# A change to a kernel

A Trainium2 kernel in raw Bass. Each change is traced through the code before it is run; then its result is given, and at the end why.

## The inputs

From the reference program:

~~~python
kernel_name = 'mk_recurrent_d1_jaxref_r4_6749d9'
~~~

The reference program's inputs, by name, type and shape:

~~~text
L0_attn_x: float32 [8, 512, 512]
L0_attn_Wq: float32 [512, 512]
L0_attn_bq: float32 [512]
L0_attn_Wk: float32 [512, 512]
L0_attn_bk: float32 [512]
L0_attn_Wv: float32 [512, 512]
L0_attn_bv: float32 [512]
L0_attn_Wo: float32 [512, 512]
L0_attn_bo: float32 [512]
L0_ffn_SU_ug: float32 [512]
L0_ffn_SU_dp: float32 [2048]
L0_ffn_Wscale_ug: float32 [4096]
L0_ffn_Wscale_dp: float32 [512]
L0_ffn_W_up: float32 [2048, 512]
L0_ffn_W_gate: float32 [2048, 512]
L0_ffn_W_down: float32 [512, 2048]
~~~

## The kernel

This version passes the check below. Parts that the changes do not touch are left out, as marked.

~~~python
from contextlib import ExitStack
import concourse.bass as bass
from concourse import mybir
F32 = mybir.dt.float32
F16 = mybir.dt.float16
BF16 = mybir.dt.bfloat16
I32 = mybir.dt.int32
ALU = mybir.AluOpType
ACT = mybir.ActivationFunctionType
AX_X = mybir.AxisListType.X
REDUCE_MAX = bass.bass_isa.ReduceOp.max
P = 128
CHUNKS, T, D = 8, 512, 512
F = 2048
HEAD_DIM = D // 16
KB = D // P
TB = T // P
NI = F // P
EPS = 1e-5
PAIRS = CHUNKS // 2
FP = NI // 2
QKV_GROUPS = 6
GROUPS = QKV_GROUPS + 2 * FP
LOADS = GROUPS + 2 * (KB + 1)
RING = (1, 2, 3, 4, 0)
X_SCALE = 256.0
TOP, TOP_SUM = 14, 12
TINY, TINY_ROOT = 27, 77
TINY_SQUARE = 2.0 ** -100
EXPONENT = 0x7F800000
ROOT_BITS = 127 << 22
INVERSE_ROOT_BITS, NEWTON_STEPS = 0x5F3759DF, 3
MARGIN = 1.02
BK, BV, BQ, SU_UG, SU_DP, WS_GATE, WS_UP = 0, 4, 8, 12, 16, 32, 48
VECS = 64
K, V, Q, O = range(4)
IS_GATE, IS_UP = 3, 4
GATE, UP = 0, 1
HI, LO = 0, 1
B11, B21, B22, T1, T2, T3, T4 = range(7)
B12 = T1
PLAIN_B = ((B11, B12), (B21, B22))
S1, S2, S3, S4, A11, A12, A22 = range(7)
P1, P6, P7, P4, P5, P3, P2 = range(7)
FACTORS = ((A11, B11), (S2, T2), (S3, T3), (A22, T4), (S1, T1), (S4, B22), (A12, B21))
CHAIN_BANKS, LEFT_BANKS, RIGHT_BANKS = (0, 1), (2, 3), (4, 5)
FIRST_BLOCKS = ((0, B11), (0, B21), (1, B11), (1, B21), (0, B12), (0, B22), (1, B12), (1, B22))
FIRST_CHUNKS = (0, 1)
FIRST_TOKENS = {B11: 0, B21: 1, B12: 2, B22: 3}
ROW_OF, CHUNK_OF = (0, 1, 1, 0), (0, 1, 0, 1)
TILE_OF = tuple(2 * r + c for r, c in zip(ROW_OF, CHUNK_OF))
C11, C22, C21, C12 = range(4)
PLAIN_BANKS = (0, 1, 2, 3)
FOLD_BANK, DOWN_FOLD_BANK, NORM_BANK = (4, 5), (6, 7), 7
D_BANK = (7, 0, 1, 2)
R_BANK = (3, 4, 5, 6)
QUADS = (0, 2, 1, 3)
DOWN_FROM, DOWN_EVERY = 20, 16
SCALE_DOWN_AT, FOLD_DOWN_AT, TAKE_DOWN_AT = 4, (7, 9, 11, 13), (9, 11, 13, 14)
DOWN_HIGH_AT, DOWN_LOW_AT = 14, 15
S_TILES = (2, 6, 10) + tuple(4 * g + 1 for g in range(17, 21))
S_EARLY = len(S_TILES)
S_RING = S_EARLY + 5
S_LATE_FROM = 5
STATS_AT = (16, 18)
S_OWN = 3
FLY_AT = {9: (0, 0), 10: (0, 1)}
FOLD_HIGH_AT, FOLD_LOW_AT = {(14, 0): 0, (15, 1): 0}, {(15, 0): 0, (17, 1): 0}
for _i in range(1, FP):
    FLY_AT[8 * _i + 8], FLY_AT[8 * _i + 9] = (_i, 0), (_i, 1)
    FOLD_HIGH_AT[8 * _i + 11, 0], FOLD_HIGH_AT[8 * _i + 15, 1] = _i, _i
    FOLD_LOW_AT[8 * _i + 13, 0], FOLD_LOW_AT[8 * _i + 16, 1] = _i, _i
EARLY_STORES = (3, 5)
def kind_of(g):
    return g % 3 if g < QKV_GROUPS else IS_GATE + (g - QKV_GROUPS) % 2
ON_ACT = (K, Q, IS_GATE)
def tiles_before(p, g):
    return 4 * (p * sum(kind_of(j) in ON_ACT for j in range(GROUPS)) + sum(kind_of(j) in ON_ACT for j in range(g)))
def nth(p, g):
    return GROUPS * (p - 1) + g
def group_order(g):
    if g == 0:
        return [(0, P1), (0, P2), (0, P6), (0, P5), (0, P7), (1, P1)]
    head = [(g - 1, P4), (g, P6), (g - 1, P3), (g, P2), (g, P7)]
    if g < GROUPS - 1:
        return head + [(g + 1, P1), (g, P5)]
    return head + [(g, P5), (g, P4), (g, P3)]
ORDER = [at for g in range(GROUPS) for at in group_order(g)]
def products_to(p, g, m):
    return len(ORDER) * (p - 1) + ORDER.index((g, m)) + 1
def down_of(n):
    e, at = divmod(n - DOWN_FROM, DOWN_EVERY)
    return (e, at) if 0 <= e < KB else (None, None)
def late_sums(g):
    n = S_RING + g - S_LATE_FROM
    return n if S_RING <= n < GROUPS else None
def slot_of(p, n):
    return RING[(LOADS * (p - 1) + n) % len(RING)]
def loads_into(p, n):
    return (4 if slot_of(p, n) in (3, 4) else 0) + (LOADS * (p - 1) + n) // len(RING) + 1
def build(nc, x, x_t, wk_t, wv_t, wq_t, wo_t, ug_t, down_t, vecs, rows, ident_in, hada_in, signs_in, out):
    scr_g = nc.dram_tensor("scr_g", (GROUPS, P, 4096), F16, kind="Internal").ap()
    scr_f = nc.dram_tensor("scr_f", (2 * FP, P, 1024), F32, kind="Internal").ap()
    scr_d = nc.dram_tensor("scr_d", (KB, P, KB, 1024), F16, kind="Internal").ap()
    scr_m = nc.dram_tensor("scr_m", (2, 2 * TB, P), F32, kind="Internal").ap()
    scr_o = nc.dram_tensor("scr_o", (P, 4096), F16, kind="Internal").ap()
    with ExitStack() as ctx_stack:
        def sb(name, shape, dt=F32):
            return ctx_stack.enter_context(nc.sbuf_tensor(name, shape, dt))
        def sem(name):
            return ctx_stack.enter_context(nc.semaphore(name))
        h_all = sb("h_all", [P, FP * 2048])
        raw_ug = h_all[:, :].rearrange("p (i m k n) -> p i m k n", i=FP, m=2, k=KB)
        h_late = h_all[:, 2048 * (FP - 2):].bitcast(F16)
        h = h_all[:, :].bitcast(F16).rearrange("p (i t s n) -> p i t s n", i=FP, t=4, s=2)
        ring = sb("ring", [P, 5, 4096], F16)
        xops = sb("xops", [P, 2, 2, 7, 512], F16)
        work = sb("work", [P, 14, 512])
        x_ln, t_sums = work[:, 0:8, :], work[:, 8:12, :]
        spread = work[:, 8:12, :].rearrange("p (m c) n -> p m c n", m=2)
        ctx = sb("ctx", [P, 9, 512])
        x_res = sb("x_res", [P, TB, 512])
        gate_g = sb("gate_g", [P, 2, 512])
        s_f = sb("s_f", [P, 2, 512])
        row = sb("row", [P, 2, D])
        bo_row, ws_row = row[:, 0, :], row[:, 1, :]
        ident, hada = sb("ident", [P, P]), sb("hada", [P, P])
        signs = sb("signs", [P, P], F16)
        vec = sb("vec", [P, VECS])
        raw_attn = [ctx[:, 0:4, :], ctx[:, 5:9, :], x_res[:, :, :]]
        raw_o = x_res[:, :, :]
        fly = x_res[:, :, :].rearrange("p a n -> p (a n)").rearrange("p (m a b n) -> p m a b n", m=2, a=2, b=2)
        down_squares = x_res[:, 0:2, :].bitcast(BF16).rearrange("p a n -> p (a n)").rearrange("p (r n) -> p r n", r=KB)
        def attn_unkept():
            return ring[:, 4, 0:2048].bitcast(BF16)
        def squares(i):
            return (s_f if i % 2 == 0 else gate_g)[:, :, :].rearrange("p a n -> p (a n)").bitcast(BF16)
        def stats_in(t):
            return (s_f if t < 2 else gate_g)[:, t % 2, :]
        def stage(q):
            return (s_f if q % 4 < 2 else gate_g)[:, q % 2, :]
        amax = sb("amax", [P, 12])
        amax_all = sb("amax_all", [P, 12])
        M_SU, M_GATE, M_UP, M_COEF, M_DOWN = 4, 5, 6, 7, 8
        norms = sb("norms", [P, 2 * NI])
        minus_half = sb("minus_half", [P, 2 * TB])
        ones = sb("ones", [P, 1], BF16)
        pw = sb("pw", [P, NI])
        s_attn, i_attn = sb("s_attn", [P, 4]), sb("i_attn", [P, 4])
        bv_in = sb("bv_in", [P, KB])
        s_ugw, i_ugw = sb("s_ugw", [P, 4]), sb("i_ugw", [P, 4])
        s_ug, s_w, i_ug, i_w = s_ugw[:, 0:2], s_ugw[:, 2:4], i_ugw[:, 0:2], i_ugw[:, 2:4]
        su_out = sb("su_out", [P, 2, KB])
        su2, bound = sb("su2", [P, 1]), sb("bound", [P, NI])
        s_h, i_h = sb("s_h", [P, NI]), sb("i_h", [P, NI])
        gate_out, up_out = sb("gate_out", [P, NI]), sb("up_out", [P, NI])
        coef_down = sb("coef_down", [P, NI])
        coef_e = sb("coef_e", [P, NI])
        s_d, i_d = sb("s_d", [P, KB]), sb("i_d", [P, KB])
        stats = sb("stats", [P, 2 * TB, 6])
        mean_var = sb("mean_var", [P, 2 * TB, 2])
        var_eps, rstd = sb("var_eps", [P, 2 * TB]), sb("rstd", [P, 2 * TB])
        newton = sb("newton", [P, 2 * TB])
        mean_root = sb("mean_root", [P, 2, 2 * TB])
        ctx_max, ctx_max_all = sb("ctx_max", [P, 9]), sb("ctx_max_all", [P, 1])
        s_c, i_c = sb("s_c", [P, 1]), sb("i_c", [P, 1])
        o_in, o_out = sb("o_in", [P, 1]), sb("o_out", [P, 1])
        bank = [ctx_stack.enter_context(nc.psum_tensor(f"bank{i}", [P, 512], F32)) for i in range(8)]
        ident_loaded, vec_loaded, hada_loaded = sem("ident_loaded"), sem("vec_loaded"), sem("hada_loaded")
        rows_loaded = sem("rows_loaded")
        x_first_loaded = [sem(f"x_first_loaded{t}") for t in range(2 * TB)]
        x_t_loaded = [sem(f"x_t_loaded{c}") for c in range(2)]
        stats_loaded, stats_taken = sem("stats_loaded"), sem("stats_taken")
        mean_root_made, mean_root_stored, spread_loaded = sem("mean_root_made"), sem("mean_root_stored"), sem("spread_loaded")
        attn_raw_loaded = [sem(f"attn_raw_loaded{m}") for m in range(4)]
        ug_loaded = [sem(f"ug_loaded{i}") for i in range(FP)]
        d_loaded = [sem(f"d_loaded{e}") for e in range(KB)]
        d_stored = [sem(f"d_stored{e}") for e in range(KB)]
        slot_loaded = [sem(f"slot_loaded{s}") for s in range(5)]
        piece_stored = [sem(f"piece_stored{s}") for s in range(3)]
        stage_stored = [sem(f"stage_stored{s}") for s in range(4)]
        s_loaded, s_stored = sem("s_loaded"), sem("s_stored")
        o_stored = sem("o_stored")
        x_res_loaded = [sem(f"x_res_loaded{t}") for t in range(TB)]
        out_stored = [sem(f"out_stored{t}") for t in range(TB)]
        prep_step = sem("prep_step")
        halves_set, ones_set = sem("halves_set"), sem("ones_set")
        attn_squared, attn_bounded, attn_scaled = sem("attn_squared"), sem("attn_bounded"), sem("attn_scaled")
        squared, normed = sem("squared"), sem("normed")
        norms_read = sem("norms_read")
        max_ready, max_all_ready = sem("max_ready"), sem("max_all_ready")
        flown_hi, flown_split = sem("flown_hi"), sem("flown_split")
        coef_ready, su_ready, flown = sem("coef_ready"), sem("su_ready"), sem("flown")
        fold_done, stage_made = sem("fold_done"), sem("stage_made")
        attn_hi, ug_hi, piece_made = sem("attn_hi"), sem("ug_hi"), sem("piece_made")
        s_summed, s_hi, s_made = sem("s_summed"), sem("s_hi"), sem("s_made")
        d_squared, d_bounded, d_flown = sem("d_squared"), sem("d_bounded"), sem("d_flown")
        d_folded, d_scaled, d_hi, d_made = sem("d_folded"), sem("d_scaled"), sem("d_hi"), sem("d_made")
        o_max_ready, o_bounded, o_scaled = sem("o_max_ready"), sem("o_bounded"), sem("o_scaled")
        o_hi, o_made = sem("o_hi"), sem("o_made")
        var_ready, rstd_ready, xn_ready, xp_done = sem("var_ready"), sem("rstd_ready"), sem("xn_ready"), sem("xp_done")
        x_hi, t_made = sem("x_hi"), sem("t_made")
        x_made, x_ready = sem("x_made"), sem("x_ready")
        plain_done, product_done = sem("plain_done"), sem("product_done")
        copied, summed = sem("copied"), sem("summed")
        act_tiles, phi_made, kv_made, scanned = sem("act_tiles"), sem("phi_made"), sem("kv_made"), sem("scanned")
        ctx_made = sem("ctx_made")
        ctx_max_ready, ctx_max_all_ready, ctx_split = sem("ctx_max_ready"), sem("ctx_max_all_ready"), sem("ctx_split")
        h_made, h_hi, h_ready = sem("h_made"), sem("h_hi"), sem("h_ready")
        quad_done, o_done = sem("quad_done"), sem("o_done")
        z_ready, gate_ready, o_read, out_ready = sem("z_ready"), sem("gate_ready"), sem("o_read"), sem("out_ready")
        block = ctx_stack.enter_context(nc.Block())
        def half_slot(n):
            return ring[:, n // 2, 2048 * (n % 2):2048 * (n % 2) + 2048]
        def first_piece(n):
            return half_slot(n % 3).rearrange("p (s k r n) -> p s k r n", s=2, k=KB, r=2)
        def sum_part(n, a):
            return half_slot(3 + a) if n < S_RING else h_late[:, 2048 * a:2048 * a + 2048]
        def s_raw(n):
            return sum_part(n, 0).bitcast(F32).rearrange("p (k r n) -> p k r n", k=KB, r=2)
        def s_sum(n):
            return sum_part(n, 1).bitcast(F32).rearrange("p (o k n) -> p o k n", o=4, k=2)
        def s_out(n):
            return sum_part(n, 2).rearrange("p (s m) -> p s m", s=2)
        def weight_of(slot, s, b, kk):
            if b < A11:
                return ring[:, slot, 2048:4096].rearrange("p (s o k n) -> p s o k n", s=2, o=4, k=2)[:, s, b, kk, :]
            plain = ring[:, slot, 0:2048].rearrange("p (s k r n) -> p s k r n", s=2, k=KB, r=2)
            return plain[:, s, kk + (0 if b == A11 else 2), 1 if b == A22 else 0, :]
        def quad(slot):
            return ring[:, slot, :].rearrange("p (e k s n) -> p e k s n", e=KB, k=KB, s=2)
        def o_weight(slot):
            return ring[:, slot, :].rearrange("p (k s n) -> p k s n", k=KB, s=2)
        def raw_down(e):
            return ring[:, 3 + e % 2, :].bitcast(F32).rearrange("p (k n) -> p k n", k=NI)
        def free_tokens(b0, b1, dt):
            return xops[:, :, :, b0:b1, :].rearrange("p a s b n -> p (a s) (b n)").bitcast(dt)
        fly_down = free_tokens(T3, T4 + 1, F32).rearrange("p r (k n) -> p r k n", k=KB)
        fly_first = free_tokens(T3, T4 + 1, F32).rearrange("p (m a) (b n) -> p m a b n", m=2, b=2)
        flown_high = free_tokens(T2, T3, F16)
        def flown_low(i, m):
            return raw_ug[:, i, m, 0:2, :].rearrange("p k n -> p (k n)").bitcast(F16)
        def made_down(e):
            return ring[:, 3 + e % 2, :].rearrange("p (k s n) -> p k s n", k=NI, s=2)
        def ctx_f(n):
            return ctx[:, n + 1, :]
        def ctx_s(n):
            return ctx[:, n, :].bitcast(F16).rearrange("p (s n) -> p s n", s=2)
        def tokens(c):
            return x[c, :, :].rearrange("(t p) d -> p t d", p=P)
        def attn_rows(w, fp):
            return w.rearrange("p k (r f n) -> p f k r n", r=2, f=2)[:, fp, :, :, :]
        def tile(g, j):
            return work[:, 4 * (g % 3) + j, :]
        def exp_tile(n):
            return work[:, 12 + n % 2, :]
        def plain_bank(g, j):
            return bank[PLAIN_BANKS[(4 * g + j) % len(PLAIN_BANKS)]]
        def chain_bank(g):
            return bank[CHAIN_BANKS[g % 2]]
        def left_bank(g):
            return bank[LEFT_BANKS[g % 2]]
        def right_bank(g):
            return bank[RIGHT_BANKS[g % 2]]
        def wait_taken(eng, p, g, j):
            kind = kind_of(g)
            if kind in ON_ACT:
                eng.wait_ge(act_tiles, tiles_before(p, g) + j + 1)
            elif kind == V:
                eng.wait_ge(kv_made, 8 * p + 4 * (g // 3) + j + 1)
            else:
                eng.wait_ge(h_made, 32 * p + 4 * ((g - QKV_GROUPS) // 2) + j + 1)
        def wait_free(eng, p, g, j):
            if g < 3:
                eng.wait_ge(x_ready, 2 * p + 2)
                return
            kind = kind_of(g - 3)
            i = (g - 3 - QKV_GROUPS) // 2
# ... lines 279 to 286 left out
        def tile_in(eng, p, g, j):
            if p == 0:
                eng.wait_ge(plain_done, 4 * g + j + 1)
                return plain_bank(g, j)[:, :]
            if j == C21:
                eng.wait_ge(product_done, products_to(p, g, P4))
                return chain_bank(g)[:, :]
            eng.wait_ge(summed, 3 * nth(p, g) + (1, 2, 0, 3)[j])
            return tile(g, j)
        @block.sync
        def _(sp):
            def store_stage(q):
                n, k0 = QKV_GROUPS + q // 2, 0 if q % 2 else 2
                sp.wait_ge(stage_made, q + 1)
                dst = scr_f[n - QKV_GROUPS, :, 256 * k0:256 * k0 + 512]
                sp.dma_start(dst, stage(q)).then_inc(stage_stored[q % 4], 16)
            def store_piece(n):
                sp.wait_ge(piece_made, n + 1)
                sp.dma_start(scr_g[n, :, 0:2048], half_slot(n % 3)).then_inc(piece_stored[n % 3], 16)
            def load_down(e):
                if e == 1:
                    sp.wait_ge(attn_squared, 3)
                elif e >= 2:
                    sp.wait_ge(d_stored[e - 2], 16)
                sp.dma_start(raw_down(e), down_t[e, :, :, :]).then_inc(d_loaded[e], 16)
            def store_down(e):
                sp.wait_ge(d_made, e + 1)
                src = made_down(e).rearrange("p (q k) s n -> p q (k s n)", q=KB)
                sp.dma_start(scr_d[:, :, e, :].rearrange("q p n -> p q n"), src).then_inc(d_stored[e], 16)
            def load_first_quad(n):
                if n == 0:
                    for e in range(KB):
                        sp.wait_ge(d_stored[e], 16)
                elif n >= 2:
                    sp.wait_ge(quad_done, n - 1)
                src = scr_d[QUADS[n % KB], :, :, :].rearrange("p e n -> p (e n)")
                sp.dma_start(ring[:, 3 + n % 2, :], src).then_inc(slot_loaded[3 + n % 2], 16)
            def wait_used(p, n):
                cc, q = divmod(n - GROUPS, KB + 1)
                if n < GROUPS:
                    sp.wait_ge(product_done, products_to(p, n, P3))
                elif q < KB:
                    sp.wait_ge(quad_done, KB * (2 * p + cc) + q + 1)
                else:
                    sp.wait_ge(o_done, TB * (2 * p + cc + 1))
            def load(p, n):
                slot, q = slot_of(p, n), (n - GROUPS) % (KB + 1)
                if p > 1 or n >= len(RING):
                    before = LOADS * (p - 1) + n - len(RING)
                    wait_used(1 + before // LOADS, before % LOADS)
                elif slot in (3, 4):
                    sp.wait_ge(quad_done, 7 + slot - 3)
                elif slot == 0:
                    sp.wait_ge(o_done, 2 * TB)
                    sp.wait_ge(o_stored, 16)
                else:
                    sp.wait_ge(s_stored, 16 * S_RING)
                    for s in range(3):
                        sp.wait_ge(piece_stored[s], 16 * len(range(s, GROUPS, 3)))
                if p == 1 and S_RING <= n < GROUPS:
                    sp.wait_ge(s_stored, 16 * (n + 1))
                if n < GROUPS:
                    src = scr_g[n, :, :]
                elif q < KB:
                    src = scr_d[QUADS[q], :, :, :].rearrange("p e n -> p (e n)")
                else:
                    src = scr_o
                sp.dma_start(ring[:, slot, :], src).then_inc(slot_loaded[slot], 16)
            def load_x(p):
                sp.wait_ge(h_ready, 32 * p)
                for c in range(2):
                    sp.dma_start(x_ln[:, KB * c:KB * c + KB, :], x_t[2 * p + c, :, :, :]).then_inc(x_t_loaded[c], 16)
            def spread_stats(p):
                sp.wait_ge(mean_root_made, p)
                sp.dma_start(scr_m.rearrange("m t p -> p m t"), mean_root[:, :, :], allow_slow_non_contiguous=True) \
                    .then_inc(mean_root_stored, 16)
                sp.wait_ge(mean_root_stored, 16 * p)
                sp.dma_start(spread.rearrange("p m c n -> p (m c n)"),
                             scr_m.rearrange("m t p -> (m t p)").partition_broadcast(P)).then_inc(spread_loaded, 16)
            def load_res(c):
                for t in range(TB):
                    if c:
                        sp.wait_ge(out_stored[t], 16 * c)
                    else:
                        sp.wait_ge(o_made, 1)
                    sp.dma_start(x_res[:, t, :], x[c, t * P:(t + 1) * P, :]).then_inc(x_res_loaded[t], 16)
            def store(c):
                for t in range(TB):
                    sp.wait_ge(out_ready, 4 * c + t + 1)
                    sp.dma_start(out[c, t * P:(t + 1) * P, :], x_res[:, t, :]).then_inc(out_stored[t], 16)
            for c in FIRST_CHUNKS:
                for t in range(TB):
                    sp.dma_start(x_ln[:, TB * c + t, :], x[c, t * P:(t + 1) * P, :]) \
                        .then_inc(x_first_loaded[TB * c + t], 16)
                if c == FIRST_CHUNKS[0]:
                    sp.dma_start(ident[:, :], ident_in).then_inc(ident_loaded, 16)
            for m, w in ((K, wk_t), (V, wv_t), (Q, wq_t)):
                sp.dma_start(raw_attn[m], w).then_inc(attn_raw_loaded[m], 16)
                if m == K:
                    sp.dma_start(vec[:, :], vecs).then_inc(vec_loaded, 16)
            sp.dma_start(hada[:, :], hada_in).then_inc(hada_loaded, 16)
            sp.dma_start(signs[:, :], signs_in).then_inc(hada_loaded, 16)
            sp.dma_start(row[:, :, :], rows.partition_broadcast(P)).then_inc(rows_loaded, 16)
            for i in range(FP):
                sp.dma_start(raw_ug[:, i, :, :, :], ug_t[i, :, :, :, :]).then_inc(ug_loaded[i], 16)
                if i in EARLY_STORES:
                    store_piece(EARLY_STORES.index(i))
            load_down(0)
            load_down(1)
            for n in range(GROUPS):
                if n >= QKV_GROUPS:
                    store_stage(2 * (n - QKV_GROUPS))
                    store_stage(2 * (n - QKV_GROUPS) + 1)
                if n >= len(EARLY_STORES):
                    store_piece(n)
                if n in (10, 13, 17, 21):
                    e = (n - 9) // 4
                    store_down(e)
                    if e < 2:
                        load_down(e + 2)
                if n == GROUPS - 3:
# ... lines 408 to 424 left out
            for p in range(1, PAIRS):
                for n in range(LOADS):
                    load(p, n)
                    if n == len(RING) - 1:
                        store(2 * p - 1)
                        load_res(2 * p)
                    if n == GROUPS + 4 and p < PAIRS - 1:
                        load_x(p + 1)
                        spread_stats(p + 1)
                store(2 * p)
                load_res(2 * p + 1)
            store(CHUNKS - 1)
            for t in range(TB):
                sp.wait_ge(out_stored[t], 16 * CHUNKS)
        @block.gpsimd
        def _(pool):
            pool.memset(minus_half[:, :], -0.5).then_inc(halves_set, 1)
            pool.wait_ge(halves_set, 1)
            def rstd_of(p):
                pool.wait_ge(var_ready, p)
                pool.tensor_tensor(rstd[:, :], var_eps[:, :], minus_half[:, :], ALU.pow).then_inc(rstd_ready, 1)
            def all_max(a, b):
                return pool.partition_all_reduce(amax_all[:, a:b], amax[:, a:b], P, REDUCE_MAX)
            def load_stats(p, c):
                if c:
                    pool.wait_ge(stats_taken, 2 * p - 1)
                elif p == 1:
                    pool.wait_ge(piece_made, GROUPS)
                    for s in range(4):
                        pool.wait_ge(stage_stored[s], 16 * FP)
                else:
                    pool.wait_ge(out_ready, 8 * p - 8)
                for t in range(TB):
                    pool.dma_start(stats_in(t), x[2 * p + c, t * P:(t + 1) * P, :]).then_inc(stats_loaded, 16)
            def ctx_max_of(p):
                pool.wait_ge(ctx_max_ready, p + 1)
                pool.partition_all_reduce(ctx_max_all[:, :], ctx_max[:, 8:9], P, REDUCE_MAX) \
                    .then_inc(ctx_max_all_ready, 1)
            def down_bound(e):
                pool.wait_ge(d_squared, e + 1)
                all_max(M_DOWN + e, M_DOWN + e + 1).then_inc(d_bounded, 1)
            def load_blocks(n):
                if n < S_OWN:
                    return
                if n == S_RING:
                    pool.wait_ge(quad_done, 2 * KB)
                elif n > S_OWN:
                    pool.wait_ge(s_summed, n)
                if n < QKV_GROUPS:
                    m, fp = n % 3, n // 3
                    w = attn_rows((wk_t, wv_t, wq_t)[m], fp)
                    for k in range(KB):
                        pool.dma_start(s_raw(n)[:, k, :, :], w[:, k, :, :]).then_inc(s_loaded, 16)
                else:
                    for q in (2 * (n - QKV_GROUPS), 2 * (n - QKV_GROUPS) + 1):
                        pool.wait_ge(stage_stored[q % 4], 16 * (q // 4 + 1))
                    pool.dma_start(s_raw(n).rearrange("p k r n -> p (k r n)"), scr_f[n - QKV_GROUPS, :, :]) \
                        .then_inc(s_loaded, 16)
            def store_sums(n):
                pool.wait_ge(s_made, n + 1)
                pool.dma_start(scr_g[n, :, 2048:4096], sum_part(n, 2)).then_inc(s_stored, 16)
            for m in (K, V, Q):
                pool.wait_ge(attn_squared, m + 1)
                all_max(m, m + 1).then_inc(attn_bounded, 1)
            load_blocks(0)
            for n in range(GROUPS):
                if n + 1 < GROUPS and n + 1 != S_RING:
                    load_blocks(n + 1)
                store_sums(n)
                if n == 2:
                    pool.wait_ge(max_ready, 1)
                    all_max(M_SU, M_UP + 1).then_inc(max_all_ready, 1)
                    pool.wait_ge(max_ready, 2)
                    all_max(M_COEF, M_COEF + 1).then_inc(max_all_ready, 1)
                    for e in range(KB):
                        down_bound(e)
                if n == S_EARLY - 1:
                    pool.wait_ge(o_max_ready, 1)
                    all_max(O, O + 1).then_inc(o_bounded, 1)
                    load_stats(1, 0)
                    ctx_max_of(0)
                    load_stats(1, 1)
                    rstd_of(1)
                if n + 1 == S_RING:
                    load_blocks(S_RING)
            for p in range(1, PAIRS):
                if p < PAIRS - 1:
                    load_stats(p + 1, 0)
                    load_stats(p + 1, 1)
                    rstd_of(p + 1)
                ctx_max_of(p)
        @block.scalar
        def _(act):
            def square_attn(m):
                act.wait_ge(attn_raw_loaded[m], 16)
                if m:
                    act.wait_ge(attn_squared, m)
                act.activation(attn_unkept(), raw_attn[m].rearrange("p a n -> p (a n)"), ACT.Square,
                               accum_out=amax[:, m:m + 1]).then_inc(attn_squared, 1)
            def first_x_high(a):
                kk, b = FIRST_BLOCKS[a]
                act.wait_ge(xp_done, 4 if a < 4 else 8)
                src = bank[(R_BANK if kk else D_BANK)[FIRST_TOKENS[b]]]
                act.activation(xops[:, kk, HI, b, :], src[:, :], ACT.Copy).then_inc(x_hi, 1)
            def x_high(p, kk):
                act.wait_ge(x_made, 2 * p)
                if not kk:
                    act.wait_ge(product_done, len(ORDER) * (p - 1))
                    if p == 1:
                        act.wait_ge(plain_done, 4 * GROUPS)
                act.activation(xops[:, kk, HI, B11:B21 + 1, :], x_ln[:, kk:kk + 3:2, :], ACT.Copy).then_inc(x_hi, 1)
                act.activation(xops[:, kk, HI, B22, :], x_ln[:, KB + 2 + kk, :], ACT.Copy).then_inc(x_hi, 1)
            def t_high(p, kk):
                act.wait_ge(t_made, 2 * p + kk - 1)
                act.activation(xops[:, kk, HI, T1:T4 + 1, :], t_sums, ACT.Copy).then_inc(x_hi, 1)
            def wait_half_slot(n):
                if n >= 3:
                    act.wait_ge(plain_done, 4 * n - 8)
                    act.wait_ge(piece_stored[n % 3], 16 * (n // 3))
            def attn_high(n):
                m = n % 3
                act.wait_ge(attn_scaled, m + 1)
                wait_half_slot(n)
                act.activation(first_piece(n)[:, HI, :, :, :], attn_rows(raw_attn[m], n // 3), ACT.Copy,
                               scale=s_attn[:, m:m + 1]).then_inc(attn_hi, 1)
            def square(i):
                act.wait_ge(ug_loaded[i], 16)
                if i >= 2:
                    act.wait_ge(normed, i - 1)
                act.activation(squares(i), raw_ug[:, i, :, :, :].rearrange("p m k n -> p (m k n)"), ACT.Square) \
                    .then_inc(squared, 1)
            def ug_high(n, second):
                q, k0 = 2 * (n - QKV_GROUPS) + second, 0 if second else 2
                act.wait_ge(fold_done, q + 1)
                if q < 4:
                    act.wait_ge(normed, FP)
                else:
                    act.wait_ge(stage_stored[q % 4], 16 * (q // 4))
                    act.wait_ge(piece_made, n - 1)
                if q == 0:
                    act.wait_ge(su_ready, 1)
                for k in range(2):
                    at, m = slice(256 * k, 256 * k + 256), (n - QKV_GROUPS) % 2
                    last = act.activation(stage(q)[:, at], bank[FOLD_BANK[q % 2]][:, at], ACT.Copy,
                                          scale=su_out[:, m, k0 + k:k0 + k + 1])
                last.then_inc(stage_made, 1)
                wait_half_slot(n)
                act.wait_ge(stage_made, q + 1)
                act.activation(first_piece(n)[:, HI, k0:k0 + 2, :, :].rearrange("p k r n -> p (k r n)"), stage(q),
                               ACT.Copy).then_inc(ug_hi, 1)
            def fold_high(i, m):
                act.wait_ge(flown, i + 1)
                act.wait_ge(su_ready, 1)
                if i:
                    act.wait_ge(fold_done, 4 * i - 2 + 2 * m)
                act.activation(flown_high[:, 2 * m:2 * m + 2, :],
                               raw_ug[:, i, m, :, :].rearrange("p (r k) n -> p r (k n)", r=2), ACT.Copy,
                               scale=s_w[:, m:m + 1]).then_inc(flown_hi, 1)
            def s_high(n):
                act.wait_ge(s_summed, n + 1)
                if n:
                    act.wait_ge(s_stored, 16 * n)
                src = s_sum(n).rearrange("p o k n -> p (o k n)")
                if n < QKV_GROUPS:
                    last = act.activation(s_out(n)[:, HI, :], src, ACT.Copy, scale=s_attn[:, n % 3:n % 3 + 1])
                else:
                    last = act.activation(s_out(n)[:, HI, :], src, ACT.Copy)
                last.then_inc(s_hi, 1)
            def square_down(e):
                act.wait_ge(d_loaded[e], 16)
                act.wait_ge(flown, 2 * e + 2)
                if e:
                    act.wait_ge(d_squared, e)
                act.activation(down_squares, raw_down(e).rearrange("p (r k) n -> p r (k n)", r=KB), ACT.Square,
                               accum_out=amax[:, M_DOWN + e:M_DOWN + e + 1]).then_inc(d_squared, 1)
            def down_high(e):
                for a in range(2):
                    act.wait_ge(d_scaled, 4 * e + 2 * a + 2)
                    if not a:
                        act.wait_ge(d_folded, 4 * e + 4)
                    act.activation(made_down(e)[:, 8 * a:8 * a + 8, HI, :].rearrange("p (r k) n -> p r k n", r=2),
                                   fly_down[:, 2 * a:2 * a + 2, :, :], ACT.Copy).then_inc(d_hi, 1)
            def o_high():
                act.wait_ge(o_scaled, 1)
                act.wait_ge(plain_done, 4 * GROUPS)
                act.wait_ge(piece_stored[0], 16 * 8)
                act.wait_ge(piece_stored[1], 16 * 7)
                act.activation(o_weight(0)[:, :, HI, :], raw_o, ACT.Copy, scale=s_attn[:, O:O + 1]).then_inc(o_hi, 1)
            def copy_sum(p, g, n):
                j = (C11, C12, C22)[n]
                act.wait_ge(product_done, products_to(p, g, (P1, P6, P7)[n]))
                wait_free(act, p, g, j)
                act.activation(tile(g, j), chain_bank(g)[:, :], ACT.Copy).then_inc(copied, 1)
            def take_k_or_q(p, g, j):
                m, fp = g % 3, g // 3
                f = fp + 2 * ROW_OF[j]
                n = 16 * p + 8 * fp + (4 if m == Q else 0) + j
                b = BK if m == K else BQ
                src = tile_in(act, p, g, j)
                if n % 16 >= 2:
                    act.wait_ge(phi_made, n - 1)
                act.activation(exp_tile(n), src, ACT.Exp, bias=vec[:, b + f:b + f + 1], scale=i_attn[:, m:m + 1])
                if p == 0 or j == C21:
                    wait_free(act, p, g, j)
                act.activation(tile(g, j), src, ACT.Relu, bias=vec[:, b + f:b + f + 1], scale=i_attn[:, m:m + 1]) \
                    .then_inc(act_tiles, 1)
            def take_gate(p, g, j):
                if p == 0 and g == QKV_GROUPS:
                    act.wait_ge(coef_ready, 1)
                at = (g - QKV_GROUPS) // 2 + 8 * ROW_OF[j]
                src = tile_in(act, p, g, j)
                if p == 0 or j == C21:
                    wait_free(act, p, g, j)
                act.activation(tile(g, j), src, ACT.Silu, scale=gate_out[:, at:at + 1]).then_inc(act_tiles, 1)
            def hidden_high(p, g, j):
                i = (g - QKV_GROUPS) // 2
                act.wait_ge(h_made, 32 * p + 4 * i + j + 1)
                if p:
                    act.wait_ge(quad_done, 2 * KB * p)
                act.activation(h[:, i, TILE_OF[j], HI, :], tile(g, j), ACT.Copy).then_inc(h_hi, 1)
            def take(p, g, j):
                kind = kind_of(g)
                if kind in (K, Q):
                    take_k_or_q(p, g, j)
                elif kind == IS_GATE:
                    take_gate(p, g, j)
                elif kind == IS_UP:
                    hidden_high(p, g, j)
            def late_high(n):
                if n >= 0 and kind_of(n // 4) == IS_UP:
                    hidden_high(0, n // 4, n % 4)
            def first_group(g):
                for j in range(4):
# ... lines 658 to 661 left out
                    late_high(4 * g + j - 2)
                    if g == 0 and j == 2:
                        square(2)
                    elif g == 1 or (g == 2 and j == 0):
                        square(3 + 4 * (g - 1) + j)
                    if g < 4 and j == (0, 3, 1, 1)[g]:
                        attn_high(g + 2)
                    if j in (1, 3) and QKV_GROUPS <= g + 2 < GROUPS:
                        ug_high(g + 2, j // 2)
                    if (4 * g + j, 0) in FOLD_HIGH_AT:
# ... lines 672 to 680 left out
            def group(p, g):
# ... lines 682 to 685 left out
                copy_sum(p, g, 1)
                if g and kind_of(g - 1) == IS_UP:
                    take(p, g - 1, C22)
                if g:
                    take(p, g - 1, C21)
                copy_sum(p, g, 2)
                if g + 1 < GROUPS:
                    copy_sum(p, g + 1, 0)
                if p == 1 and late_sums(g - 1) is not None:
                    s_high(late_sums(g - 1))
                if g:
                    take(p, g - 1, C12)
                take(p, g, C11)
            def silu_outs(c):
                for t in range(TB):
                    act.wait_ge(z_ready, 4 * c + t + 1)
                    act.activation(gate_g[:, t % 2, :], gate_g[:, t % 2, :], ACT.Silu).then_inc(gate_ready, 1)
# ... lines 703 to 741 left out
        def _(dve):
            class Chain:
                def __init__(self, counter):
                    self.counter, self.n = counter, 0
                def after(self, ins):
                    self.n += 1
                    ins.then_inc(self.counter, 1)
                    dve.wait_ge(self.counter, self.n)
            prep = Chain(prep_step)
            def pow2(src, factor, scale, inverse, top=TOP, least=TINY):
                t = pw[:, 0:src.free_size()]
                prep.after(dve.tensor_scalar(t, src, factor, None, ALU.mult))
                prep.after(dve.tensor_scalar(t.bitcast(I32), t.bitcast(I32), EXPONENT, None, ALU.bitwise_and))
                prep.after(dve.tensor_scalar(inverse.bitcast(I32), t.bitcast(I32), float(least << 23),
                                             -float(top << 23), ALU.max, ALU.add))
                prep.after(dve.tensor_scalar(scale.bitcast(I32), inverse.bitcast(I32), -1.0,
                                             float(254 << 23), ALU.mult, ALU.add))
# ... lines 759 to 767 left out
            def root(t):
                prep.after(dve.tensor_scalar(t.bitcast(I32), t.bitcast(I32), 1, None, ALU.logical_shift_right))
                prep.after(dve.tensor_scalar(t.bitcast(I32), t.bitcast(I32), float(ROOT_BITS), None, ALU.add))
            def absmax(dst, src):
                return dve.tensor_reduce(dst, src, AX_X, ALU.max, apply_absolute_value=True)
            def first_stats():
                for t in [TB * c + t for c in FIRST_CHUNKS for t in range(TB)]:
                    dve.wait_ge(x_first_loaded[t], 16)
                    last = dve.bn_stats(stats[:, t, :], x_ln[:, t, :])
                prep.after(last)
                variances(0)
            def chunk_stats(p, c):
                dve.wait_ge(stats_loaded, 128 * (p - 1) + 64 * c + 64)
                for t in range(TB):
                    last = dve.bn_stats(stats[:, TB * c + t, :], stats_in(t))
                last.then_inc(stats_taken, 1)
                if c:
                    dve.wait_ge(stats_taken, 2 * p)
                    variances(p)
# ... lines 787 to 804 left out
            def scale_root():
                prep.after(dve.tensor_scalar(rstd[:, :], rstd[:, :], X_SCALE, None, ALU.mult))
            def normalise(t):
                dve.tensor_scalar(x_ln[:, t, :], x_ln[:, t, :], mean_var[:, t, 0:1], rstd[:, t:t + 1],
                                  ALU.subtract, ALU.mult).then_inc(xn_ready, 1)
            def means_and_roots(p):
                dve.wait_ge(rstd_ready, p)
                if p > 1:
                    dve.wait_ge(mean_root_stored, 16 * (p - 1))
                dve.tensor_scalar(mean_root[:, 0, :], mean_var[:, :, 0], 1.0, None, ALU.mult)
                prep.after(dve.tensor_scalar(mean_root[:, 1, :], rstd[:, :], X_SCALE, None, ALU.mult))
                dve.sem_inc(mean_root_made, 1)
            def normalise_pair(p):
                dve.wait_ge(spread_loaded, 16 * p)
                for c in range(2):
                    dve.wait_ge(x_t_loaded[c], 16 * p)
                    at = x_ln[:, KB * c:KB * c + KB, :]
                    mean, root = (spread[:, m, c, :].unsqueeze(1).to_broadcast([P, KB, T]) for m in range(2))
                    prep.after(dve.tensor_tensor(at, at, mean, ALU.subtract))
                    dve.tensor_tensor(at, at, root, ALU.mult).then_inc(x_made, 1)
            def first_x_low(a):
                kk, b = FIRST_BLOCKS[a]
                src = bank[(R_BANK if kk else D_BANK)[FIRST_TOKENS[b]]]
                dve.wait_ge(x_hi, a + 1)
                last = dve.tensor_tensor(xops[:, kk, LO, b, :], src[:, :], xops[:, kk, HI, b, :], ALU.subtract)
                if a % 4 == 3:
                    last.then_inc(x_ready, 1)
# ... lines 832 to 855 left out
            def add(p, g, j):
                at, m = ((right_bank(g), P2), (left_bank(g), P5), None, (left_bank(g), P3))[j]
                dve.wait_ge(product_done, products_to(p, g, m))
                dve.wait_ge(copied, 3 * nth(p, g) + (1, 3, 0, 2)[j])
                dve.tensor_tensor(tile(g, j), at[:, :], tile(g, j), ALU.add).then_inc(summed, 1)
            def feature(p, g, j):
                n = 16 * p + 8 * (g // 3) + (4 if g % 3 == Q else 0) + j
                dve.wait_ge(act_tiles, tiles_before(p, g) + j + 1)
                dve.scalar_tensor_tensor(tile(g, j), exp_tile(n), 1.0, tile(g, j), ALU.min, ALU.add) \
                    .then_inc(phi_made, 1)
# ... lines 866 to 874 left out
            def scan(p, g, j):
                dve.wait_ge(kv_made, 8 * p + 4 * (g // 3) + j + 1)
                dve.tensor_tensor_scan(tile(g, j), tile(g, j), tile(g, j), 0.0, ALU.add, ALU.bypass) \
                    .then_inc(scanned, 1)
            def context(p, g, j):
                fp = g // 3
                if p:
                    dve.wait_ge(o_done, 2 * TB * p)
                dve.wait_ge(phi_made, 16 * p + 8 * fp + 4 + j + 1)
                dve.wait_ge(scanned, 8 * p + 4 * fp + j + 1)
                dve.tensor_tensor(ctx_f(4 * fp + TILE_OF[j]), tile(g, j), tile(g - 1, j), ALU.mult) \
                    .then_inc(ctx_made, 1)
            def hidden(p, g, j):
                at = (g - QKV_GROUPS) // 2 + 8 * ROW_OF[j]
                dve.wait_ge(act_tiles, tiles_before(p, g - 1) + j + 1)
                src = tile_in(dve, p, g, j)
                if p == 0 or j == C21:
                    wait_free(dve, p, g, j)
                dve.scalar_tensor_tensor(tile(g, j), src, up_out[:, at:at + 1], tile(g - 1, j),
                                         ALU.mult, ALU.mult).then_inc(h_made, 1)
            def hidden_low(p, g, j):
                if kind_of(g) != IS_UP:
                    return
                i = (g - QKV_GROUPS) // 2
                at = h[:, i, TILE_OF[j], :, :]
                dve.wait_ge(h_hi, 32 * p + 4 * i + j + 1)
                dve.tensor_tensor(at[:, LO, :], tile(g, j), at[:, HI, :], ALU.subtract).then_inc(h_ready, 1)
# ... lines 902 to 913 left out
            def ctx_absmax(p):
                dve.wait_ge(ctx_made, 8 * p + 8)
                for n in range(8):
                    last = absmax(ctx_max[:, n:n + 1], ctx_f(n))
                prep.after(last)
                dve.tensor_reduce(ctx_max[:, 8:9], ctx_max[:, 0:8], AX_X, ALU.max).then_inc(ctx_max_ready, 1)
            def ctx_scale(p):
                dve.wait_ge(ctx_max_all_ready, p + 1)
                pow2(ctx_max_all[:, 0:1], 1.0, s_c[:, :], i_c[:, :])
            def split_ctx(p, n):
                at = ctx_s(n)
                if n:
                    dve.wait_ge(ctx_split, 8 * p + n)
                prep.after(dve.tensor_scalar(at[:, HI, :], ctx_f(n), s_c[:, 0:1], None, ALU.mult))
                dve.scalar_tensor_tensor(at[:, LO, :], ctx_f(n), s_c[:, 0:1], at[:, HI, :],
                                         ALU.mult, ALU.subtract).then_inc(ctx_split, 1)
# ... lines 930 to 938 left out
            def attn_low(n):
                m = n % 3
                at = first_piece(n)
                dve.wait_ge(attn_hi, n + 1)
                dve.scalar_tensor_tensor(at[:, LO, :, :, :], attn_rows(raw_attn[m], n // 3), s_attn[:, m:m + 1],
                                         at[:, HI, :, :, :], ALU.mult, ALU.subtract).then_inc(piece_made, 1)
            def ug_low(n, second):
                q, k0 = 2 * (n - QKV_GROUPS) + second, 0 if second else 2
                at = first_piece(n)[:, :, k0:k0 + 2, :, :].rearrange("p s k r n -> p s (k r n)")
                dve.wait_ge(ug_hi, q + 1)
                last = dve.tensor_tensor(at[:, LO, :], stage(q), at[:, HI, :], ALU.subtract)
                if second:
                    last.then_inc(piece_made, 1)
# ... lines 952 to 1034 left out
            def fold_low(i, m):
                dve.wait_ge(flown_hi, 2 * i + m + 1)
                dve.scalar_tensor_tensor(flown_low(i, m).rearrange("p (r n) -> p r n", r=2),
                                         raw_ug[:, i, m, :, :].rearrange("p (r k) n -> p r (k n)", r=2),
                                         s_w[:, m:m + 1], flown_high[:, 2 * m:2 * m + 2, :],
                                         ALU.mult, ALU.subtract).then_inc(flown_split, 1)
# ... lines 1041 to 1075 left out
            def take_down(e, j):
                dve.wait_ge(d_folded, 4 * e + j + 1)
                src = bank[DOWN_FOLD_BANK[j % 2]][:, :].rearrange("p (k n) -> p k n", k=KB)
                dve.tensor_tensor(fly_down[:, j, :, :], src,
                                  coef_e[:, KB * j:KB * j + KB].unsqueeze(2).to_broadcast([P, KB, P]),
                                  ALU.mult).then_inc(d_scaled, 1)
# ... lines 1082 to 1090 left out
            def o_absmax():
                dve.wait_ge(attn_raw_loaded[O], 16)
                absmax(amax[:, O:O + 1], raw_o.rearrange("p a n -> p (a n)")).then_inc(o_max_ready, 1)
            def o_scale():
                dve.wait_ge(o_bounded, 1)
                pow2(amax_all[:, O:O + 1], 1.0, s_attn[:, O:O + 1], i_attn[:, O:O + 1])
                prep.after(dve.tensor_scalar(o_in[:, :], i_attn[:, O:O + 1], i_attn[:, V:V + 1], HEAD_DIM ** -0.5,
                                             ALU.mult, ALU.mult))
                dve.sem_inc(o_scaled, 1)
            def o_low():
                at = o_weight(0)
                dve.wait_ge(o_hi, 1)
                dve.scalar_tensor_tensor(at[:, :, LO, :], raw_o, s_attn[:, O:O + 1], at[:, :, HI, :],
                                         ALU.mult, ALU.subtract).then_inc(o_made, 1)
            def gate_argument(c, t):
                dve.wait_ge(quad_done, KB * c + KB)
                dve.tensor_tensor(gate_g[:, t % 2, :], bank[D_BANK[t]][:, :], ws_row, ALU.mult).then_inc(z_ready, 1)
            def out_scale():
                prep.after(dve.tensor_scalar(o_out[:, :], i_c[:, :], o_in[:, 0:1], None, ALU.mult))
# ... lines 1110 to 1118 left out
            def residual(c, t):
                dve.wait_ge(x_res_loaded[t], 16 * (c + 1))
                dve.tensor_tensor(x_res[:, t, :], x_res[:, t, :], s_f[:, t % 2, :], ALU.add).then_inc(out_ready, 1)
# ... lines 1122 to 1136 left out
            def first_weights(g, part):
                if g < 4 and part == (0, 3, 1, 1)[g]:
                    attn_low(g + 2)
                if g == 2 and part == 3:
                    read_norms()
                if 4 * g + part in FLY_AT:
# ... lines 1143 to 1150 left out
                else:
                    for m in range(2):
                        if (4 * g + part, m) in FOLD_LOW_AT:
                            fold_low(FOLD_LOW_AT[4 * g + part, m], m)
                if part == 0 and QKV_GROUPS <= g + 1 < GROUPS:
                    ug_low(g + 1, True)
                if part == 2 and QKV_GROUPS <= g + 2 < GROUPS:
                    ug_low(g + 2, False)
                e, at = down_of(4 * g + part)
# ... lines 1160 to 1172 left out
            def first_group(g):
                for j in range(4):
                    use(0, g, j)
                    if g:
                        hidden_low(0, g - 1, j)
                    first_weights(g, j)
            def group(p, g):
# ... lines 1180 to 1192 left out
                use(p, g, C11)
                if p == 1 and late_sums(g - 1) is not None:
                    s_low(late_sums(g - 1))
                if p == 1 and late_sums(g) is not None:
                    s_sums(late_sums(g))
                if p < PAIRS - 1:
# ... lines 1199 to 1280 left out
        def _(pe):
            def plain_tile(g, j):
                at, r, c = first_piece(g), ROW_OF[j], CHUNK_OF[j]
                terms = [(kk, dh, s, xs) for kk in range(2) for dh in range(2) for s, xs in ((HI, HI), (HI, LO), (LO, HI))]
                for n, (kk, dh, s, xs) in enumerate(terms):
                    mm = pe.matmul(plain_bank(g, j)[:, :], at[:, s, 2 * dh + kk, r, :],
                                   xops[:, kk, xs, PLAIN_B[dh][c], :],
                                   start=(n == 0), stop=(n == len(terms) - 1))
                mm.then_inc(plain_done, 1)
            def wait_plain_bank(g, j):
                n = 4 * g + j - len(PLAIN_BANKS)
                if n >= 0:
                    wait_taken(pe, 0, n // 4, n % 4)
# ... lines 1294 to 1328 left out
            def first_group(g):
                pe.wait_ge(piece_made, g + 1)
                for j in range(4):
                    if g == 0 and j < 2:
                        pe.wait_ge(x_ready, j + 1)
                    wait_plain_bank(g, j)
                    plain_tile(g, j)
                    n = 4 * g + j - (2 if g == 0 else 3)
                    if (2 if g else 0) <= n < FP:
                        norm(n)
                    if QKV_GROUPS <= g + 2 < GROUPS and j in (0, 2):
                        fold(g + 2, j // 2)
                    e, at = down_of(4 * g + j)
# ... lines 1342 to 1364 left out
            def product(p, g, m):
# ... lines 1366 to 1374 left out
                for a, (kk, s, xs) in enumerate(terms):
                    mm = pe.matmul(to[:, :], weight_of(slot, s, b, kk), xops[:, kk, xs, c, :],
                                   start=(a == 0 and m in (P1, P2, P5)), stop=(a == 5),
                                   skip_group_check=True)
                mm.then_inc(product_done, 1)
# ... lines 1380 to 1427 left out
            def down_part(c, a, ts):
# ... lines 1429 to 1436 left out
                for b in range(KB):
# ... lines 1438 to 1442 left out
                    for t in ts:
                        if a == 0 and b == 0:
                            wait_down_bank(c, t)
                        cols = slice(t * P, (t + 1) * P)
                        for n, (s, ws) in enumerate(((HI, HI), (HI, LO), (LO, HI))):
                            mm = pe.matmul(bank[D_BANK[t]][:, :], at[:, s, cols], w[:, :, ws, :],
                                           start=(a == 0 and b == 0 and n == 0),
                                           stop=(a == KB - 1 and b == KB - 1 and n == 2))
                if ts[-1] == TB - 1:
                    mm.then_inc(quad_done, 1)
            def down_quad(c, a):
                for ts in ((0, 1), (2, 3)) if a == 0 else ((0, 1, 2, 3),):
                    down_part(c, a, ts)
            def out_product(c, t):
# ... lines 1457 to 1459 left out
                if t == 0:
# ... lines 1461 to 1463 left out
                    else:
                        pe.wait_ge(slot_loaded[slot], 16 * loads_into(p, n))
                    if p == 0 and cc == 0:
                        wait_taken(pe, 0, GROUPS - 1, PLAIN_BANKS.index(R_BANK[0]))
                        pe.wait_ge(stage_made, 4 * FP)
# ... lines 1469 to 1498 left out
def kernel(**inputs):
# ... lines 1500 to 1502 left out
    def part(name):
        return np.asarray(inputs[name])
    def by_partition(v):
        return np.asarray(v).reshape(-1, P).T
    def rows_of(w):
        return w.T.reshape(KB, P, D).transpose(1, 0, 2)
    def pairs_of(w):
        return w.reshape(2, FP, P, KB, P).transpose(1, 4, 3, 0, 2).reshape(FP, P, KB, 2 * P)
# ... lines 1511 to 1531 left out
    args = [nc.dram_tensor(k, v.shape, mybir.dt.from_np(v.dtype), kind="ExternalInput").ap()
            for k, v in arrays.items()]
    args.append(nc.dram_tensor("out", (CHUNKS, T, D), F32, kind="ExternalOutput").ap())
# ... lines 1535 to 1538 left out
~~~

## The check

Each version is built for the chip and then run in the instruction-level simulator with its race detector on. The run must end, and the outputs must be finite and agree with the reference within bounds. A version can fail by a data race, a semaphore race, a deadlock, NaN or inf, wrong values, a read of memory that it has not written, or a refusal by the build. The simulator fills memory that was never written with NaN and refuses most reads of bytes that still belong to an earlier tile.

## Change 1, to the kernel above

~~~diff
--- before.py
+++ after.py
@@ -61,7 +61,7 @@
 S_TILES = (2, 6, 10) + tuple(4 * g + 1 for g in range(17, 21))
 S_EARLY = len(S_TILES)
 S_RING = S_EARLY + 5
-S_LATE_FROM = 5
+S_LATE_FROM = 4
 STATS_AT = (16, 18)
 S_OWN = 3
 FLY_AT = {9: (0, 0), 10: (0, 1)}
@@ -215,7 +215,10 @@
         def first_piece(n):
             return half_slot(n % 3).rearrange("p (s k r n) -> p s k r n", s=2, k=KB, r=2)
         def sum_part(n, a):
-            return half_slot(3 + a) if n < S_RING else h_late[:, 2048 * a:2048 * a + 2048]
+            if n < S_RING:
+                return half_slot(3 + a)
+            at = 3 if a == 2 and n % 2 else a
+            return h_late[:, 2048 * at:2048 * at + 2048]
         def s_raw(n):
             return sum_part(n, 0).bitcast(F32).rearrange("p (k r n) -> p k r n", k=KB, r=2)
         def s_sum(n):
@@ -582,7 +585,9 @@
                                scale=s_w[:, m:m + 1]).then_inc(flown_hi, 1)
             def s_high(n):
                 act.wait_ge(s_summed, n + 1)
-                if n:
+                if n > S_RING:
+                    act.wait_ge(s_stored, 16 * n - 16)
+                elif n:
                     act.wait_ge(s_stored, 16 * n)
                 src = s_sum(n).rearrange("p o k n -> p (o k n)")
                 if n < QKV_GROUPS:
~~~

### Trace

1. The hunks.
   - `S_LATE_FROM` goes from 5 to 4, which moves the late sums (pair 1, `late_sums`) one group earlier.
   - `sum_part`: for n >= `S_RING`, part 2 (`s_out`) becomes part 3 of `h_late` when n is odd.
   - `s_high`: the wait on `s_stored` drops from `16 * n` to `16 * n - 16` for n > `S_RING`.

2. Constants. FP = 8, GROUPS = 6 + 16 = 22, `S_EARLY` = 7 and `S_RING` = 12. `late_sums(g)` = 8 + g: before, it was 7 + g for g 5..14; now g 4..13 give n 12..21. All ten late sums are still covered.

3. Is part 3 inside `h_late`? `h_late` starts at float 2048*6 = 12288 of 16384, so it holds 4096 floats, or 8192 F16. Part 3 is 6144..8191, which ends exactly at the end. The operands keep their dtype and shape, so bounds and legality close.

4. Does part 3 collide with hidden data? It is `h` at i = 7, tiles 2 and 3. Pair 0's matmul reads end before `pool.wait_ge(quad_done, 2 * KB)` in `load_blocks(12)`, and `s_high(13)` follows through `s_loaded` and `s_summed`. Pair 1 writes i = 7 at g = 21, whose weights need `load(1, 21)`, gated by `s_stored` at 352, all 22 stores. That closes by this wait, since 352 is the full total and no later store exists.

5. Can the earlier start deadlock? In `group(1, 4)`, `s_sums(12)` comes after `use(p, g, C11)`. Group 4 needs `load(1, 4)`, which waits `o_done` 8; `load(1, 3)` already waited `quad_done` 8. Pool's `load_blocks(12)` needs `quad_done` 8 and stage stores. `load(1, 0)` needed `s_stored` 192, so sums 0..11 were stored. No cycle appears in the printed lines; the body of `s_sums` is left out.

6. Do `s_raw` and `s_sum` stay single-buffered safely? Their parts 0 and 1 are unchanged. `load_blocks(n)` waits `s_summed` n, so `s_raw` has been read. The vector queue issues `s_low(n - 1)` before `s_sums(n)`, and `s_low` follows `s_high` in the pipeline; its exact wait is left out.

7. The relaxed wait by arithmetic. n = 12 takes the `elif` and waits 192. n = 13 waits 192 and writes part 3. n = 14 waits 208, meant as "stores 0..12 done", and rewrites part 2, which store 12 reads. n = 21 waits 320, stores 0..19, and rewrites part 3, read by store 19. The count is right if stores finish one at a time.

8. Do they? Pool issues them with `pool.wait_ge(s_made, n + 1)` and `pool.dma_start(scr_g[n, :, 2048:4096], sum_part(n, 2)).then_inc(s_stored, 16)`. Formerly `s_high(n)` waited 16 * n, so stores 0..n-1 had ended before `s_made` n + 1 and store n: one in flight. Now `s_high(13)` needs only 192, so `s_made` 14 can come while store 12 is in flight. Pool then issues store 13 on the same semaphore.

9. What does 208 then mean? The Trainium skill's DMA page says a transfer's 16 increments come from separate engines finishing independently, and that with two transfers in flight on one semaphore a count can be met by the later one's early completions. Store 12 at +10 and store 13 at +6 give 208 with store 12 unfinished.

10. Does another line order stores 12 and 13? Pool's `load_blocks(14)`, before `store_sums(13)`, waits `s_summed` 14 and stage stores, not `s_stored`. Pool's queue order does not order completion. The sync engine's `load(1, 12)` waits 208, but it comes after group 7 has been used, while `s_high(13)` runs in group 6 and `s_high(14)` in group 7. Nothing printed holds store 13 for store 12; `s_low` is left out, and a wait there is not shown.

11. A victim: `sp.wait_ge(s_stored, 16 * (n + 1))` in `load(1, n)` for n = 20 can also be met with part of store n + 1, so `scr_g[20]` may be read early. Elsewhere the overlapping stores have one semaphore per slot (`piece_stored[n % 3]`, `stage_stored[q % 4]`); here two buffers share one.

12. Weighing. Bounds, reuse of `h` and progress all close. The fault is that `s_stored` now counts two unordered stores while waits need a specific one. The ambiguity lies in the ordering itself, whatever the timing; an early read and wrong data are only its possible consequence. A semaphore race is forecast.

Verdict before the run: it fails with a semaphore race (chance of passing: 12 in 100).

### Result

The version failed with a semaphore race.

~~~text
SemaphoreRace: SP (I-325) waits for semaphore $152 s_stored >= 336, which can be met by Pool (I-744) (incremented it to 336) and also by Pool (I-746) (incremented it to 352): on hardware the wait may pass after either.
~~~

## Trying a fix

Step 11 found this. SP's `s_stored >= 336` is `load(1, 20)`; I-744 is store 20, reaching 336, and I-746 is store 21, reaching 352. Pool must order consecutive stores, while keeping both output buffers.

~~~diff
--- before.py
+++ after.py
@@ -486,4 +486,6 @@
             def store_sums(n):
                 pool.wait_ge(s_made, n + 1)
+                if n:
+                    pool.wait_ge(s_stored, 16 * n)
                 pool.dma_start(scr_g[n, :, 2048:4096], sum_part(n, 2)).then_inc(s_stored, 16)
             for m in (K, V, Q):
~~~

Pool issues store n only after stores 0 to n - 1 have given all `16 * n` increments, so every later increment is ordered after those that SP or `s_high` counts. The two buffers and the earlier start stay. The added wait depends only on stores already issued, so it should close no cycle. The remaining risk is a second fault in left-out `s_sums` or `s_low`, exposed by the earlier start. Chance of passing: 88 in 100.

The patched version passed the check.

The passing run confirms that the patch removes the race and that its wait closes no cycle; it was not run on a chip. It cures the fault but orders more than needed: store n may not overlap store n - 1, and Pool's queue, later `load_blocks` included, is held meanwhile. So "Pool must order consecutive stores" was too strict: one completion semaphore per output buffer, with the waits in `s_high` and `load` counted on it, would also remove the ambiguity and let two stores overlap. For n up to 12 `s_high(n)` already ensured this. The forecast's risk in left-out `s_sums` or `s_low` did not show.

## Why change 1 failed

In the passing kernel, the wait for `16 * n` in `s_high(n)` ran before `s_made` n + 1 and so before store n, which kept one store in flight.

The rule is in the Trainium skill's DMA page: a transfer's 16 increments come from engines that finish independently, so a later transfer's increments can fill a shared count. A chip could be harmed, since the page reports stale data read in this pattern: `scr_g[20]` may be loaded before it has landed (not run).

The trace in hindsight. Steps 8 to 11 decided it. The message's pair is the one in step 11, with n = 20; steps 9 and 10 used `s_high(14)` at 208, which the message does not mention. Recounted: 8 + g, 192, 208, 320 and 352 all hold. Steps 5, 6 and 10 leaned on left-out `s_sums` and `s_low`; the result settles step 10's doubt for stores 20 and 21, and the pass of the patched version answers the deadlock question of step 5 with the earlier start kept. The patched version does not have the early read of step 11.

To carry over. When a second buffer lets a wait be relaxed so that two DMA stores may be in flight, check every wait on their completion semaphore, on other engines too. If both stores increment one semaphore, and the later store's increments are ordered neither after the wait nor after the earlier store's increments, no count below their joint total shows that the earlier one has landed.
